# A change to a kernel

A Trainium2 kernel in raw Bass. Each change is traced through the code before it is run; then its result is given, and at the end why.

## The inputs

From the reference program:

~~~python
kernel_name = 'mk_adaln_ffn_d1_seqx_r2_033c92'
~~~

The reference program's inputs, by name, type and shape:

~~~text
x: float32 [32, 128, 2048]
condB_codebook: float32 [32]
L0_cond_weight: float32 [2048, 2048]
L0_cond_scale_log: float32 [2048, 16, 1]
L0_cond_lora_A: float32 [64, 2048]
L0_cond_lora_B: float32 [2048, 64]
L0_ffn_W_base: float32 [2048, 2048]
L0_ffn_b_base: float32 [2048]
L0_ffn_A_w: float32 [16, 2048]
L0_ffn_B_w: float32 [2048, 16]
L0_ffn_router_w: float32 [8, 2048]
L0_ffn_cores: float32 [8, 16, 16]
~~~

## The kernel

This version passes the check below. Parts that the changes do not touch are left out, as marked.

~~~python
import numpy as np
from contextlib import ExitStack
import concourse.bass as bass
import concourse.mybir as mybir
F32 = mybir.dt.float32
F32R = mybir.dt.float32r
I32 = mybir.dt.int32
U8 = mybir.dt.uint8
ALU = mybir.AluOpType
ACT = mybir.ActivationFunctionType
AXX = mybir.AxisListType.X
D = 2048
H = D // 2
NB = 16
NQ = 2 * NB
NT = 32
NE = 8
NR = 16
XW = NE + NR
DX = D + XW
NC = 32
NJ = NC - 1
NP = 7
NV = NJ - NP
NA, MK = NP - 1, NV - 1
# ... lines 26 to 31 stand in the diff
NCH = 5
GROW = float(2.0 ** 100)
FULL = 255.0
NG = len(GROUP)
FIRST = tuple(sum(GROUP[:g]) for g in range(NG + 1))
GC_BEFORE = tuple(NCH * sum(n - 1 for n in GROUP[1:max(g, 1)]) for g in range(NG))
LAST = NG - 1
N0 = GROUP[0]
NMAX = max(GROUP)
NF, FINAL_WHOLE, FINAL_LEVELS = 5, 2, (2, 5, 6)
UNTIL_TOKENS, UNTIL_WEIGHTS = (16, 24, 32), (0, 18, 26, 32)
RAW = 2 * NMAX + 3
HIGH = 2 * NMAX
NM = 5
NS = NB * NCH
RING = 6
AHEAD = 3
ACT_CHUNKS, DVE_CHUNKS = (0, 1, 2), (3, 4)
PER_SLOT = tuple(len(range(p, NT, 3)) for p in range(3))
PER_RING = tuple(len(range(r, NS, RING)) for r in range(RING))
HOME = (2, 2, 0, 0, 1, 1)
GUEST = {4: 2, 5: 0}
GUEST_LAST = {2: 0, 3: 1, 10: 0, 11: 1}
RELEASED = (NS - 4, NS - 2, NS)
QUAD = ((1, 4), (5, 4), (9, 4), (13, 3))
# ... lines 57 to 60 left out
PAIRS = NT // 2
HX = DX // 2
SEG = ((832, HX), (624, 832), (416, 624), (208, 416), (0, 208))
# ... lines 64 to 66 left out
FACTOR = {1: ("A11", 0), 2: ("A12", 1), 3: ("S4", 2), 4: ("A22", 3), 5: ("S1", 4), 6: ("S2", 5), 7: ("S3", 6)}
TARGET = {1: (0, 0), 2: (0, 0), 3: (0, 1), 4: (1, 0), 5: (1, 1), 6: (0, 1), 7: (1, 1)}
ORDER = ((1, 2), (5, 2), (1, 1), (6, 2), (3, 2), (1, 0), (7, 2), (5, 1), (6, 1), (5, 0), (6, 0), (3, 1), (7, 1), (3, 0),
         (7, 0), (2, 2), (2, 1), (2, 0), (4, 2), (4, 1), (4, 0))
NPR = len(ORDER)
# ... lines 72 to 86 stand in the diff
    return next(g for g in range(NG) if FIRST[g] <= b < FIRST[g + 1])
def startup():
# ... lines 89 to 106 left out
class Background:
    def __init__(self):
# ... lines 109 to 115 stand in the diff
            yield ("effect", self.q)
            self.q, self.j = self.q + 1, 0
# ... lines 118 to 121 left out
    def levels(self, until, share, consumed):
        left = NV * (until - self.q) - self.j
        for _ in range(max(0, left - int(self.total * (1 - share)))):
            yield from self.level(consumed)
    def begin(self, until):
        self.total = NV * (until - self.q) - self.j
def weights_of(g, back):
    until = UNTIL_WEIGHTS[g]
# ... lines 130 to 141 left out
def tokens_of(g, back):
    until = UNTIL_TOKENS[g]
    back.begin(until)
    for t in range(NT):
        for c in range(NCH):
            yield ("chunk", g, t, c)
            if c == 2 and t + 2 < NT:
                yield ("x_split", g, t + 2)
# ... lines 150 to 155 stand in the diff
        yield ("copied", n, i)
        yield ("formed", n, i)
    if k == OPERANDS_AT[-1]:
        yield ("lowered", n)
# ... lines 160 to 165 stand in the diff
            yield ("small_factors", s - 8)
        if s in LOW_AT:
# ... lines 168 to 180 left out
        after = {4: (("peak", a),), 5: (("pair_high", p + 1), ("pair_sums", p + 1)), 6: (("weigh", a), ("peak", b)),
                 8: (("weigh", b),), 9: (("turn", a),), 11: (("mix", a),), 12: (("sharpen", a),),
                 13: (("sums_high", p + 1), ("pair_low", p + 1)), 14: (("turn", b),), 15: (("mix", b), ("second", p, 0)),
                 16: (("sharpen", b),), 17: (("second", p, 1), ("first_done", p)),
                 18: (("second", p, 2),), 19: (("second", p, 3),)}
# ... lines 186 to 191 left out
def walk():
    yield from startup()
    back = Background()
# ... lines 195 to 201 stand in the diff
    def __init__(self, nc, ctx):
# ... lines 203 to 205 left out
        raw = [self.space(H * 4) for _ in range(RAW)]
        self.wr = [self.put(f"wr{r}", at, H) for r, at in enumerate(raw)]
        self.wl = [self.put(f"wl{r}", at, H, F32R) for r, at in enumerate(raw)]
        self.wh = [self.take(f"wh{r}", H, F32R) for r in range(HIGH)]
        at_wh = self.top - HIGH * H * 4
        self.lbh = self.put("lbh", at_wh, D, F32R)
        self.lb = self.put("lb", at_wh + 8192, D)
        self.lbl = self.put("lbl", at_wh + 8192, D, F32R)
        self.ds = [self.put(f"ds{k}", at_wh + 16384 + 4096 * k, H) for k in range(NDS)]
        self.la = self.put("la", at_wh + 28672, 640)
        at_g = [self.top + k * 4 * DX for k in (N0 - 1, NMAX + N0 - 1)]
        at_first = self.top
        self.gh = [self.take(f"gh{k}", DX, F32R) for k in range(NMAX)]
        self.gl = [self.take(f"gl{k}", DX, F32R) for k in range(NMAX)]
        at_x = [self.space(NMAX * 512) for _ in range(3)]
        self.xw = [self.put(f"xw{p}", at, NMAX * 128) for p, at in enumerate(at_x)]
        self.xl = [self.put(f"xl{p}", at, NMAX * 128, F32R) for p, at in enumerate(at_x)]
        at_v = self.top + NMAX * 512
        self.xh = [self.take(f"xh{p}", NMAX * 128, F32R) for p in range(3)]
        self.vh = self.put("vh", at_v, H, F32R)
        at_p = [self.space(DX * 4) for _ in range(3)]
        self.part = [self.put(f"part{p}", at, DX) for p, at in enumerate(at_p)]
# ... lines 228 to 242 left out
        self.pp = self.take("pp", H)
        self.tm = [self.take("tm0", H), self.put("tm1", at_v, H)]
        self.mk = [self.take(f"mk{k}", H, U8) for k in range(NM)]
        self.mp = [self.take(f"mp{k}", H, U8) for k in range(2)]
# ... lines 247 to 254 left out
        self.th = self.take("th", NJ)
        self.bj = self.take("bj", NJ)
        self.dj = self.take("dj", NJ)
        self.d0 = self.take("d0", 1)
# ... lines 259 to 264 stand in the diff
        both = [[self.put(f"op{kp}{k}", ops[kp][k], DX, F32R) for k in range(7)] for kp in range(2)]
        self.oh = [[t[:, 0:HX] for t in ts] for ts in both]
        self.ol = [[t[:, HX:DX] for t in ts] for ts in both]
# ... lines 268 to 288 left out
        def bank(name, n=1):
            return ctx.enter_context(nc.psum_tensor(name, [128, n * 512], F32))[:]
        self.acc = bank("acc", 2)
        self.pd = bank("pd")
# ... lines 293 to 298 stand in the diff
        if s in GUEST:
            p = GUEST[s]
            return self.xw[p], self.xl[p], self.xh[p]
        return self.kw[s % RING], self.kl[s % RING], self.kh[s % RING]
    def put(self, name, at, n, dtype=F32, rows=128):
        return self.nc.alloc_sbuf_tensor_at(name, [rows, n], dtype, offset=at)[:]
    def space(self, size):
        at = self.top
        self.top += -(-size // 32) * 32
        return at
    def take(self, name, n, dtype=F32):
        return self.put(name, self.space(n * (1 if dtype is U8 else 4)), n, dtype)
def grouped(t, a):
    return t.rearrange("p (a i) -> p a i", a=a)
def quarter(t, i, j):
    return t[:, 512 * i:512 * (i + 1)].rearrange("p (a j i) -> p a j i", a=2, j=2)[:, :, j, :]
def per_group(t, g0, n):
    return t[:, g0:g0 + n].unsqueeze(2).to_broadcast([128, n, 128])
def width(c):
    return CUT[c + 1] - CUT[c]
def cols(c):
    return slice(CUT[c], CUT[c + 1])
# ... lines 321 to 327 left out
def halves(t):
    return t.rearrange("p (h i) -> p h i", h=2)
def read_before(i):
    same = [j for j in range(NPR) if ORDER[j][1] == ORDER[i][1] and (ORDER[j][0] in (2, 3, 5)) == (ORDER[i][0] in (2, 3, 5))]
    return same[same.index(i) - 1] - (NPR if i == same[0] else 0)
def added_before(i):
    same = [j for j in range(i) if ORDER[j][1] == ORDER[i][1] and TARGET[ORDER[j][0]] == TARGET[ORDER[i][0]]]
# ... lines 335 to 341 left out
def slot_round(g, t):
    return 16 * (g * PER_SLOT[t % 3] + t // 3 + 1)
# ... lines 344 to 346 left out
def wait_consumed(e, S, q):
# ... lines 348 to 352 left out
    else:
        e.wait_ge(S["used"], NS * g)
def wait_final_row(e, S, k):
    if k in (0, 1, 4):
        r = FINAL_ROW + min(k, 2)
# ... lines 358 to 370 stand in the diff
    late += [(q, j) for q in range(2 * N0, NQ) for j in range(5, NV, 3)]
    return dict(zip(late, range(NDELTA)))
DELTA_AT = delta_places()
LAST_DELTA = max(DELTA_AT)
def lora_columns(Q):
    first = 128 * (Q == 0)
# ... lines 377 to 432 left out
    cb, cn, th, dj, sm, u = R.cb, R.cn, R.th, R.dj, R.sm, R.u
# ... lines 434 to 468 left out
def sync_program(e, R, S, io, part, delta, out):
    def raw(q):
# ... lines 471 to 476 stand in the diff
        e.wait_ge(S["lal"], Q)
        if Q == 1:
            e.wait_ge(S["pd"], NARROW)
        e.dma_start(R.la[:, 0:128 * n], io["la"][:, 128 * first:128 * (first + n)]).then_inc(S["la"], 16)
    def delta_out(n):
        ot, p = n % 16, n // 2 % NDS
        first, many = QUAD[n // 16]
# ... lines 484 to 496 left out
        at = r % NB if r < FINAL_ROW + 2 else FINAL_ROW % NB + 4
        e.dma_start(R.rows[r % 3], io["wb"][at]).then_inc(S[f"r{r % 3}"], 16)
    def final_row(k):
        if k >= NF:
            e.wait_ge(S["row"], FINAL_ROW + k - NF + 1)
        e.dma_start(R.fr[k % NF], io["wb"][FINAL_ROW % NB + k]).then_inc(S[f"f{k}"], 16)
    def weight(g, s):
        r, c, t, w = s % RING, s // NB, s % NB, slot_width(g, s)
        if s >= RING:
# ... lines 506 to 516 stand in the diff
        if g == LAST:
            first = 2 * (HX - SEG[c % NCH][1])
            e.dma_start(R.ring(s, True)[0][:, 0:w], io["ws"][t][:, first:first + w]).then_inc(S[f"k{r}"], 16)
# ... lines 520 to 531 stand in the diff
        else:
# ... lines 533 to 540 stand in the diff
            e.wait_ge(S["bw0"], 1)
        if n < 3:
            e.dma_start(R.bw[32 * n:32 * n + NR, :], io["bw"]).then_inc(S["bw"], 16)
        elif n < 5:
            k = 64 * (n - 3) + NR
            e.dma_start(R.bw[k:k + 1, :], io["b"]).then_inc(S["bb"], 16)
        else:
            k = 32 * (n - 5)
            if n == 5:
                e.wait_ge(S["cr0"], 1)
# ... lines 551 to 557 stand in the diff
            e.wait_ge(S["ps"], NPR * (p - 1))
        a, n = FIRST[LAST] * 128, 512
        for k in range(2):
            e.dma_start(R.px[p % 2][:, n * k:n * (k + 1)], io["x"][2 * p + k][:, a:a + n]).then_inc(S[f"xs{p % 2}"], 16)
# ... lines 562 to 599 left out
        row(r)
    for ev in walk():
# ... lines 602 to 608 stand in the diff
                if n % 2:
                    delta_out(n)
# ... lines 611 to 649 left out
        elif what == "chunk":
            g, t, c = at
# ... lines 652 to 667 stand in the diff
            p = at[0]
            if p + 1 < PAIRS:
# ... lines 670 to 680 left out
def tensor_program(e, R, S):
# ... lines 682 to 694 left out
        at, ot = unit_at(n), slice(n % 16 * 128, (n % 16 + 1) * 128)
        first, last = lora_columns(n // 16)
# ... lines 697 to 728 left out
    def final(k):
        b = N0 - 1
        at, kh = slice(k * 128, (k + 1) * 128), R.rh[k % 3]
        for c in range(NCH):
# ... lines 733 to 750 left out
            if k == NB // 2 - 1:
                if own(b, c):
                    done = one(bank, b, c)
                done.then_inc(S["g0"], 1)
        if k < NB // 2 - 1:
            done.then_inc(S["row"], 1)
# ... lines 757 to 763 stand in the diff
            b, v = FIRST[g] + i, c * n + i
            q = 2 * b + h
            bank = R.m[v % NCH]
# ... lines 767 to 779 left out
            if i == n - 1:
                done.then_inc(S["used"], 1)
            elif t == NB - 1:
                done.then_inc(S["gc"], 1)
    def last_slot(s):
        kp, at, t = s // NS, s // NB, s % NB
# ... lines 786 to 791 stand in the diff
            b, v = FIRST[LAST] + 2 * kp + i, 2 * at + i
            q, o = 2 * b + h, b * 128 - HX
            bank = R.m[v % NCH]
# ... lines 795 to 806 left out
            done = e.matmul(bank[:, 0:2 * w], low, kh, start=False, stop=t == NB - 1 and not one)
            if one:
                done = e.matmul(bank[:, w + c0 - a:w + c1 - a], R.idn, R.idn[:, c0 - o:c1 - o], start=False, stop=True)
        done.then_inc(S["used"], 1)
    def product(g, t, c, stop):
# ... lines 812 to 818 stand in the diff
            done = e.matmul(R.m[c][:, 0:w], xl, gh, start=False, stop=stop and k == n - 1)
        return done
    def ready(g, t, c):
        if t == 0:
            n = GROUP[g]
            if g == 0:
# ... lines 825 to 830 stand in the diff
            at = 256 * (int(name[1]) - 1) + 128 * kp
            return R.pxh[s][:, 768 + at:768 + at + 128], R.psl[s][:, at:at + 128]
        low = 512 + 256 * kp + 128 if name == "A22" else at
# ... lines 834 to 845 left out
        bank = chain[r][:, 0:c1 - c0]
# ... lines 847 to 857 left out
        for kp in range(2):
# ... lines 859 to 906 left out
    for ev in walk():
        what, at = ev[0], ev[1:]
# ... lines 909 to 915 left out
        elif what == "slot":
            if at[0] == LAST:
                last_slot(at[1])
            else:
# ... lines 920 to 925 stand in the diff
            second(*at)
# ... lines 927 to 930 left out
def scalar_program(e, R, S):
# ... lines 932 to 946 left out
        at, p, ot, many = unit_at(n), n // 2 % NDS, n % 2 * 128, QUAD[n // 16][1]
# ... lines 948 to 953 left out
    def unit(q, j):
# ... lines 955 to 959 left out
        else:
            if m >= NM:
                e.wait_ge(S["ac"], summed((m - NM) // MK, (m - NM) % MK + 1))
            e.activation(R.mk[m % NM], w, ACT.Identity, bias=R.bj[:, j:j + 1], scale=GROW).then_inc(S["mk"], 1)
        if j in mask_places(q):
            i = mask_places(q).index(j)
            k = NP * q + i
# ... lines 967 to 972 stand in the diff
            e.wait_ge(S["pd"], UNITS)
            e.wait_ge(S["lal"], len(QUAD))
            for p in range(NDS):
# ... lines 976 to 981 stand in the diff
        e.wait_ge(S["we"], 2 * N0)
        e.activation(R.vh[:, at], R.wr[raw_of(2 * N0 - 1)][:, at], ACT.Copy).then_inc(S["vh"], 1)
# ... lines 984 to 988 left out
    def weight(g, s):
        r, w = s % RING, slot_width(g, s)
        e.wait_ge(S[f"k{r}"], k_landed(g, s))
        kw, _, kh = R.ring(s, g == LAST)
        e.activation(kh[:, 0:w], kw[:, 0:w], ACT.Copy).then_inc(S["gh"], 1)
# ... lines 994 to 997 left out
    def chunk_out(g, c):
        n = GROUP[g]
        for i in range(n):
# ... lines 1001 to 1003 left out
            else:
                e.wait_ge(S["used"], NS * (g - 1) + NB * (c + 1))
# ... lines 1006 to 1013 stand in the diff
        e.wait_ge(S["mc"], NCH * t + c + 1)
        e.activation(R.part[t % 3][:, cols(c)], R.m[c][:, 0:width(c)], ACT.Copy).then_inc(S["ea"], 1)
    def low_weights(k):
        at = slice(512 * k, 512 * (k + 1))
# ... lines 1018 to 1024 left out
        kp, (a, z) = n // NCH, SEG[n % NCH]
# ... lines 1026 to 1070 left out
    for ev in walk():
        what, at = ev[0], ev[1:]
# ... lines 1073 to 1103 left out
        elif what == "chunk":
            g, t, c = at
            if g == 0 and (c - 1) in ACT_CHUNKS:
                evacuate(t, c - 1)
# ... lines 1108 to 1113 stand in the diff
            copied(*at)
        elif what == "pair_high":
# ... lines 1116 to 1124 left out
def vector_program(e, R, S):
    def lora_a(Q):
        (c0, c1), lo = lora_columns(Q), slice(64, 128)
# ... lines 1128 to 1145 left out
    for _ in book:
# ... lines 1147 to 1189 left out
        q, at = 2 * N0 - 1, slice(FINAL_WHOLE * 128, H)
# ... lines 1191 to 1196 left out
    def low_part(k, c, bank, count):
        e.wait_ge(S["hi"], count)
        e.tensor_tensor(R.gl[k][:, cols(c)], bank[:, 0:width(c)], R.gh[k][:, cols(c)].bitcast(F32),
                        ALU.subtract).then_inc(S["lo"], 1)
    def evacuate(g, t, c):
        p = R.part[t % 3][:, cols(c)]
        if g == 0 and c in DVE_CHUNKS:
            if t >= 3 and c == DVE_CHUNKS[0]:
# ... lines 1205 to 1215 stand in the diff
        kw, kl, kh = R.ring(s, g == LAST)
        e.tensor_tensor(kl[:, 0:w], kw[:, 0:w], kh[:, 0:w].bitcast(F32),
                        ALU.subtract).then_inc(S["gl"], 1)
    def formed(n, i):
        kp, (c0, c1) = n // NCH, SEG[n % NCH]
# ... lines 1221 to 1224 left out
            e.tensor_tensor(R.ol[kp][k][:, c0:c1], bank, R.oh[kp][k][:, c0:c1].bitcast(F32), ALU.subtract).then_inc(S["ol"], 1)
# ... lines 1226 to 1249 left out
        before = added_before(i)
        if before is not None:
            e.wait_ge(S["rd"], NPR * p + before + 1)
        at = R.pq[k][:, c0:c1]
# ... lines 1254 to 1256 left out
        at = R.pq[pair_part(t)][:, second_cols(u)]
# ... lines 1258 to 1288 left out
    for ev in walk():
        what, at = ev[0], ev[1:]
# ... lines 1291 to 1315 left out
        elif what == "chunk":
# ... lines 1317 to 1319 left out
            elif t:
                evacuate(g, t - 1, NCH - 1)
# ... lines 1322 to 1332 stand in the diff
        elif what == "slot":
            g, s = at
# ... lines 1335 to 1352 left out
def gpsimd_program(e, R, S):
    def normalise(q):
        w, d = R.wr[raw_of(q)], R.dl[q % 2]
        e.wait_ge(S[f"w{raw_of(q)}"], 16 * (q // RAW + 1))
        if q == 1:
            e.wait_ge(S["dl"], NARROW)
        else:
            e.wait_ge(S[f"dq{q % 2}"], 16 * (q // 2))
        e.tensor_tensor(w, w, d, ALU.add).then_inc(S["wg"], 1)
        e.wait_ge(S["wg"], q + 1)
        e.wait_ge(S["es"], SCALE_FIRST if q < 2 else SCALE_READY)
        e.tensor_tensor(grouped(w, 8), grouped(w, 8), per_group(R.rs, 8 * q, 8), ALU.mult).then_inc(S["n"], 1)
# ... lines 1365 to 1367 left out
        e.tensor_scalar(R.pp, R.mp[NP * q % 2], R.dj[:, NV:NV + 1], R.cn[:, 0:1], ALU.mult, ALU.add).then_inc(S["tm"], 1)
    def spare_scaled(q, i):
        k = NP * q + i
        e.wait_ge(S["mp"], k + 1)
        if k == 0:
            e.wait_ge(S["bk"], BOOK_READY)
        if q >= 2 * N0:
            e.wait_ge(S["pp"], NA * q + i - 1)
        elif i in (2, 3):
            e.wait_ge(S["pp"], NA * q + 1)
        elif i > 3:
            e.wait_ge(S["pp"], NA * q + i - 2)
        elif q:
            e.wait_ge(S["pp"], NA * q + i - 1)
        e.tensor_scalar(R.tm[scaled_level(q, i)], R.mp[k % 2], R.dj[:, NV + i:NV + i + 1], 0.0 if i else R.cn[:, 0:1],
                        ALU.mult, ALU.add).then_inc(S["tm"], 1)
    def spare_added(q, i):
# ... lines 1385 to 1393 left out
        first = R.tm[scaled_level(q, 0)] if i == 1 and q < 2 * N0 else R.pp
        e.tensor_tensor(R.pp, first, R.tm[scaled_level(q, i)], ALU.add).then_inc(S["pp"], 1)
    def effective(q):
        w = R.wr[raw_of(q)]
        e.wait_ge(S["cl"], q + 1)
        e.tensor_tensor(grouped(w, 8), grouped(w, 8), per_group(R.sc, 8 * q, 8), ALU.mult).then_inc(S["ws"], 1)
# ... lines 1400 to 1413 stand in the diff
            e.wait_ge(S["th"], 4 * n + i + 1)
            e.tensor_tensor(R.ol[kp][k][:, c0:c1], R.tt[:, 208 * i:208 * i + c1 - c0], R.oh[kp][k][:, c0:c1].bitcast(F32),
                            ALU.subtract).then_inc(S["tl"], 1)
    def pair_sums(p):
        s = p % 2
        a11, a12, a21, a22 = (quarter(R.px[s], k // 2, k % 2) for k in range(4))
        s1, s2, s3, s4 = (grouped(R.ps[s][:, 256 * k:256 * (k + 1)], 2) for k in range(4))
# ... lines 1421 to 1429 left out
        x, xl, xh = R.px[s], R.pxl[s], R.pxh[s]
# ... lines 1431 to 1447 left out
        at = slice(h * H, (h + 1) * H)
# ... lines 1449 to 1453 left out
    for ev in walk():
        what, at = ev[0], ev[1:]
        if what == "unit":
            q, j = at
            if j in SPARE_AT:
# ... lines 1459 to 1465 stand in the diff
                elif i == 0:
# ... lines 1467 to 1472 left out
                else:
# ... lines 1474 to 1480 stand in the diff
        elif what == "effect":
# ... lines 1482 to 1488 left out
        elif what == "split":
            split(*at)
# ... lines 1491 to 1498 stand in the diff
            pair_sums(*at)
        elif what == "pair_low":
            pair_low(*at)
def build(nc, io, out):
    part = nc.dram_tensor("part", [NT, 128, DX], F32, kind="Internal").ap()
    delta = nc.dram_tensor("delta", [NB, 128, D], F32, kind="Internal").ap()
    with ExitStack() as ctx:
        R = Room(nc, ctx)
        S = {name: ctx.enter_context(nc.semaphore(f"s_{name}")) for name in COMPUTE}
# ... lines 1508 to 1548 left out
    io = {k: nc.dram_tensor(f"in_{k}", a.shape, F32, kind="ExternalInput").ap() for k, a in arrays.items()}
# ... lines 1550 to 1553 left out
~~~

## The check

Each version is built for the chip and then run in the instruction-level simulator with its race detector on. The run must end, and the outputs must be finite and agree with the reference within bounds. A version can fail by a data race, a semaphore race, a deadlock, NaN or inf, wrong values, a read of memory that it has not written, or a refusal by the build. The simulator fills memory that was never written with NaN and refuses most reads of bytes that still belong to an earlier tile.

## Change 1, to the kernel above

~~~diff
--- before.py
+++ after.py
@@ -26,6 +26,7 @@
 SPARE_AT = (0, 3, 6, 10, 13, 16, 19)
 FIRST_AT, EARLY_AT = (1, 3, 5, 8, 11, 14, 17), (0, 1, 3, 6, 10, 13, 16)
 NORM_AT, SPLIT_EVERY = 8, 6
+ON_SCALAR = tuple(range(18, 24)) + tuple(range(26, 32))
 GROUP = (4, 4, 4, 4)
 FINAL_ROW = NB * GROUP[0] - NB // 2
 CUT = (0, 384, 768, 1152, 1664, DX)
@@ -72,15 +73,28 @@
 OPERANDS_AT = (1, 2, 3, 4, 5)
 LOW_AT, PAIR_AT = (40, 43, 56, 59), (104, 121)
 SECOND = (506, 4)
+SW = 448
+REST = (HX - SW) // 3 * 2
+MIX = (("prod", 1), ("prod", 2), ("rest", 0, 0), ("prod", 6), ("rest", 0, 1), ("prod", 5), ("rest", 0, 2), ("prod", 7),
+       ("prod", 3), ("rest", 1, 0), ("prod", 4), ("rest", 1, 1), ("rest", 1, 2))
+MIXED = (1, 2)
+MIX_FIRST, MIX_LAST = 1, PAIRS - 2
+NMIX = MIX_LAST - MIX_FIRST + 1
+SUM_SLOT = {4: 0, 6: 1, 5: 2, 3: 3}
+SPARE_RAW = {1: (3, 4, 2), 2: (0, 1, 10)}
+SPLITS = {1: tuple(range(8, 16)), 2: (16, 18, 20, 22, 17, 19, 21, 23), 3: (24, 26, 25, 27, 28, 29, 30, 31)}
+SPLIT_POS = {q: 8 * (g - 1) + k for g, qs in SPLITS.items() for k, q in enumerate(qs)}
+LATE_SPLITS = {20: 28, 24: 29, 28: 30, 32: 31}
 COMPUTE = (
     "es", "bk", "lbh", "lbl", "lah", "lal", "pd", "dl", "wg", "n", "mk", "mp", "ac", "tm", "pp", "cl", "ws", "we", "wh", "wl",
     "row", "fs", "fa", "vh", "vl", "rh", "rl", "g0", "hi", "lo", "used", "gc", "gh", "gl", "xh", "xl", "mc", "ea", "ed",
     "bw0", "bshi", "bs", "cr0", "s1", "s0",     "mx", "nm", "ex", "sm", "rc", "pr", "z", "pz", "zt", "pm", "mh", "ml",
+    "br", "bh", "bl", "qs", "qh", "ql",
     "oh", "ol", "xe", "tt", "th", "tl", "ys", "yh", "yl", "ps", "rd", "lw", "lr",
 )
 LOADS = (
     "sl", "lb0", "lb1", "lb2", "la0", "cb", "id", "la", "ds0", "ds1", "ds2", "dq0", "dq1", *(f"w{r}" for r in range(RAW)), "r0", "r1", "r2", "f2", "f3", "f5", "f6", "f7",
-    *(f"k{r}" for r in range(RING)), "x0", "x1", "x2", "pi0", "pi1", "pi2", "po0", "po1", "po2",
+    *(f"k{r}" for r in range(RING)), "x0", "x1", "x2", "x3", "pi0", "pi1", "pi2", "po0", "po1", "po2",
     *(f"pj{k}" for k in range(5)), *(f"ou{k}" for k in range(5)), "xs0", "xs1", "bw", "bb", "cr",
 )
 def group_of(b):
@@ -109,7 +123,7 @@
         self.q, self.j, self.split = 2 * N0, 1 + len(FINAL_LEVELS), 2 * N0
     def level(self, consumed):
         yield ("unit", self.q, self.j)
-        if self.j % SPLIT_EVERY == SPLIT_EVERY - 1 and (self.q, self.j) > LAST_DELTA:
+        if self.j % SPLIT_EVERY == SPLIT_EVERY - 1 and (self.q, self.j) > LAST_DELTA and self.split < 2 * FIRST[2]:
             yield from self.splits(min(self.q, self.split + 1), consumed)
         self.j += 1
         if self.j == NV:
@@ -150,6 +164,48 @@
             yield from back.levels(until, min(1.0, (NCH * t + c + 1) / (NT * NCH - 7)), 2 * FIRST[g + 1])
     yield from back.splits(2 * FIRST[g + 2], 2 * FIRST[g + 1])
     yield ("close", g)
+def mixed_tokens_of(g, back):
+    until = UNTIL_TOKENS[g]
+    back.begin(until)
+    costs = [unit_columns(u) for u in UNITS_OF[g]]
+    total, passed = sum(costs) - 7 * NCH * width(0), 0
+    for k, u in enumerate(UNITS_OF[g]):
+        p, at = u[0], k - PAIR_FIRST[g][u[0]]
+        yield ("mul", g, k)
+        if at == 0:
+            yield ("fetch", g, p)
+        if p == 0 and at in (0, 1, 2):
+            yield ("spread", g, at)
+        if p == 0 and at in (1, 2, 3, 4):
+            yield ("spread_high", g, at - 1)
+            yield ("spread_low", g, at - 1)
+        if p + 1 < PAIRS:
+            if at == 3:
+                yield ("x_split", g, 2 * p + 2)
+            if at == 4:
+                yield ("x_split", g, 2 * p + 3)
+                yield ("more", g, p)
+            if at == 5 and mixed(p + 1):
+                yield ("token_sums", g, p + 1)
+            if at == 6:
+                yield ("x_low", g, 2 * p + 2)
+            if at == 7:
+                yield ("x_low", g, 2 * p + 3)
+            if at == 9 and mixed(p + 1):
+                yield ("token_sums_high", g, p + 1)
+                yield ("token_sums_low", g, p + 1)
+        elif at < 8:
+            if g + 1 < LAST or at < 4:
+                yield ("split", SPLITS[g + 1][at])
+        if at == (9 if mixed(p) else 5):
+            yield ("half_done", g, p)
+        if p == PAIRS - 1 and at == 6:
+            yield ("next_weights", g)
+        if p == PAIRS - 1 and at == 8:
+            yield ("next_rounded", g)
+        passed += costs[k]
+        yield from back.levels(until, min(1.0, passed / total), 0)
+    yield ("close", g)
 def operand_steps(n, k):
     if k in OPERANDS_AT:
         i = OPERANDS_AT.index(k)
@@ -160,6 +216,10 @@
 def last_weights():
     for s in range(NSL):
         yield ("slot", LAST, s)
+        if s == 4:
+            yield ("cleared",)
+        if s in LATE_SPLITS:
+            yield ("split", LATE_SPLITS[s])
         if s >= NB:
             yield from operand_steps(s // NB - 1, s % NB)
         if 8 <= s < 16:
@@ -195,7 +255,9 @@
     for g in range(NG):
         if g:
             yield from weights_of(g, back)
-        if g < LAST:
+        if g in MIXED:
+            yield from mixed_tokens_of(g, back)
+        elif g < LAST:
             yield from tokens_of(g, back)
     yield from last_tokens()
 class Room:
@@ -259,6 +321,19 @@
         self.sm = self.take("sm", 2)
         assert self.top <= nc.sbuf_usable_end
         self.tmp = self.put("tmp", at_x[0], 1536)
+        self.sum_raw = [self.put(f"tr{k}", at_wh + 3584 * k, 2 * SW) for k in range(4)]
+        self.sum_h = [self.put(f"th{k}", at_wh + 3584 * k, 2 * SW, F32R) for k in range(4)]
+        self.sum_f = [self.put(f"tf{k}", at_wh + 14336 + 3584 * k, 2 * SW) for k in range(4)]
+        self.sum_l = [self.put(f"tl{k}", at_wh + 14336 + 3584 * k, 2 * SW, F32R) for k in range(4)]
+        self.gah = self.put("gah", at_first, NMAX * DX, F32R)
+        self.gal = self.put("gal", at_first + 4 * NMAX * DX, NMAX * DX, F32R)
+        self.sf = self.put("sf", at_wh + 28672, 1024)
+        self.fourth, self.sh, self.sl = {}, {}, {}
+        for g, (x, h, l) in SPARE_RAW.items():
+            self.fourth[g] = (self.put(f"xw3{g}", raw[x], 512), self.put(f"xl3{g}", raw[x], 512, F32R),
+                              self.put(f"xh3{g}", raw[x] + 2048, 512, F32R))
+            self.sh[g] = self.put(f"sh{g}", raw[h], 1024, F32R)
+            self.sl[g] = self.put(f"sl{g}", raw[l], 1024, F32R)
         row, r0 = 4 * DX, raw[0]
         ops = [[at_first + k * row for k in range(7)],
                [at_first + 7 * row, at_dl, at_op, at_op + row, at_op + 2 * row, r0 + 44864, r0 + 44864 + row]]
@@ -293,6 +368,9 @@
         self.m = [bank(f"m{c}") for c in range(NCH)]
         self.pz, self.pm, self.second = self.acc[:, 0:128], self.acc[:, 128:256], (self.acc[:, 512:1024], self.acc[:, 0:512])
         self.chain_a, self.chain_b = (self.m[2], self.m[1], self.pd), (self.m[4], self.m[3], self.m[0])
+    def token(self, g, t):
+        k = x_buffer(g, t)
+        return self.fourth[g] if k == 3 else (self.xw[k], self.xl[k], self.xh[k])
     def ring(self, s, last=False):
         if last and s in GUEST_LAST:
             return self.guest[GUEST_LAST[s]]
@@ -358,13 +436,82 @@
         e.wait_ge(S[f"r{r % 3}"], 16 * (r // 3 + 1))
     else:
         e.wait_ge(S[f"f{k}"], 16)
+def mixed(p):
+    return MIX_FIRST <= p <= MIX_LAST
+def units_of_stage():
+    units = []
+    for p in range(PAIRS):
+        if mixed(p):
+            units += [(p, *u) for u in MIX]
+        else:
+            units += [(p, "chunk", u, c) for u in range(2) for c in range(NCH)]
+    return units
+def unit_columns(u):
+    if u[1] == "prod":
+        return 6 * SW
+    return 12 * (REST if u[1] == "rest" else width(u[3]))
+def unit_bank(u):
+    if u[1] == "chunk":
+        return u[3]
+    if u[1] == "prod":
+        return 1 if u[2] in (2, 3, 5) else 0
+    return 2 + (6 * u[0] + 3 * u[2] + u[3]) % 4
+def unit_tokens(u):
+    if u[1] == "prod":
+        return (TARGET[u[2]][0],), {1: (0,), 2: (0,), 4: (1,)}.get(u[2], ())
+    return (u[2],), (u[2],)
+UNITS_OF = {g: units_of_stage() for g in MIXED}
+PAIR_FIRST = {g: {p: min(k for k, u in enumerate(UNITS_OF[g]) if u[0] == p) for p in range(PAIRS)} for g in MIXED}
+MC_BASE, ED_BASE = [0, NCH * NT], [0, len(DVE_CHUNKS) * NT]
+for _g in MIXED:
+    MC_BASE.append(MC_BASE[-1] + len(UNITS_OF[_g]))
+    ED_BASE.append(ED_BASE[-1] + len(UNITS_OF[_g]))
+def last_unit(g, t, reads):
+    return max(k for k, u in enumerate(UNITS_OF[g]) if u[0] == t // 2 and t % 2 in unit_tokens(u)[reads])
+def first_unit(g, t, reads):
+    return min(k for k, u in enumerate(UNITS_OF[g]) if u[0] == t // 2 and t % 2 in unit_tokens(u)[reads])
+def prod_unit(g, p, n):
+    return PAIR_FIRST[g][p] + MIX.index(("prod", n))
+def multiplied(g, k):
+    return MC_BASE[g] + k + 1
+def added(g, k):
+    return ED_BASE[g] + k + 1
+def bank_before(g, k):
+    return max((j for j in range(k) if unit_bank(UNITS_OF[g][j]) == unit_bank(UNITS_OF[g][k])), default=None)
+def target_before(g, k):
+    p, kind, *at = UNITS_OF[g][k]
+    same = [j for j in range(PAIR_FIRST[g][p], k) if UNITS_OF[g][j][1] == "prod" and TARGET[UNITS_OF[g][j][2]] == TARGET[at[0]]]
+    return max(same, default=None)
+def sums_count(g, p):
+    return NMIX * (g - 1) + p - MIX_FIRST + 1
+def sums_free(g):
+    return multiplied(g, prod_unit(g, MIX_LAST, 3))
+def x_buffer(g, t):
+    return t % 4 if g in MIXED else t % 3
+def x_landed(g, t):
+    if g == 0:
+        return 16 * (t // 3 + 1)
+    k = t % 4
+    return 16 * ((PER_SLOT[k] if k < 3 else 0) + NT // 4 * (g - 1) + t // 4 + 1)
+def x_released(g, k):
+    if g == 0:
+        return NCH * (3 * (PER_SLOT[k] - 1) + k + 1)
+    return multiplied(g, last_unit(g, NT - 4 + k, 1))
+def rest_columns(t, i):
+    if i < 2:
+        return t[:, HX * i + SW:HX * i + SW + REST]
+    return halves(t)[:, :, SW + REST:HX]
+def rest_bank(bank, i):
+    return bank[:, 0:REST] if i < 2 else halves(bank[:, 0:REST])
+def both_blocks(t, i, h):
+    return t.rearrange("p (a i n) -> p a i n", a=2, i=2)[:, :, i, HX * h:HX * h + SW]
 def wait_evacuated(e, S, g, t, c):
-    if g == 0 and c in ACT_CHUNKS:
+    if g in MIXED:
+        e.wait_ge(S["ed"], added(g, PAIR_FIRST[g][t // 2] + NCH * (t % 2) + c))
+    elif c in ACT_CHUNKS:
         e.wait_ge(S["ea"], len(ACT_CHUNKS) * t + ACT_CHUNKS.index(c) + 1)
-    elif g == 0:
+    else:
         e.wait_ge(S["ed"], len(DVE_CHUNKS) * t + DVE_CHUNKS.index(c) + 1)
-    else:
-        e.wait_ge(S["ed"], len(DVE_CHUNKS) * NT + NCH * NT * (g - 1) + NCH * t + c + 1)
 def delta_places():
     late = [(0, j) for j in range(6, 22, 2)] + [(1, j) for j in range(1, 7)] + [(2, 3), (2, 4)]
     late += [(q, j) for q in range(3, 2 * N0) for j in range(3, 7)]
@@ -471,6 +618,8 @@
         b, h = q // 2, q % 2
         if q >= RAW:
             wait_consumed(e, S, q - RAW)
+        if q == 2 * FIRST[LAST]:
+            e.wait_ge(S["mc"], sums_free(1))
         e.dma_start(R.wr[raw_of(q)], io["w"][b][:, h * H:(h + 1) * H]).then_inc(S[f"w{raw_of(q)}"], 16)
     def lora(Q):
         first, n = QUAD[Q]
@@ -506,11 +655,11 @@
             e.wait_ge(S["used"], NS * (g - 1) + s - RING + 1)
         if g == LAST and s in GUEST_LAST:
             if s == 2:
-                e.wait_ge(S["used"], NS * (LAST - 1))
+                e.wait_ge(S["mc"], sums_free(2))
             elif s == 3:
                 e.wait_ge(S["we"], NQ)
         elif s in GUEST:
-            e.wait_ge(S["mc"], NCH * (NT * (g - 1) + 3 * PER_SLOT[GUEST[s]] + GUEST[s] - 2))
+            e.wait_ge(S["mc"], x_released(g - 1, GUEST[s]))
         elif s < RING or first_at_home(g, s):
             p = HOME[r]
             e.wait_ge(S[f"po{p}"], 16 * g * PER_SLOT[p])
@@ -520,12 +669,17 @@
         else:
             e.dma_start(R.ring(s, g == LAST)[0][:, 0:w], io["wb"][t][:, cols(c)]).then_inc(S[f"k{r}"], 16)
     def load_x(g, t):
-        if t >= 3:
-            e.wait_ge(S["mc"], NCH * (NT * g + t - 2))
+        k = x_buffer(g, t)
+        if g == 0 and t >= 3:
+            e.wait_ge(S["mc"], NCH * (t - 2))
+        elif g and t >= 4:
+            e.wait_ge(S["mc"], multiplied(g, last_unit(g, t - 4, 1)))
         elif g:
-            e.wait_ge(S["mc"], NCH * NT * g)
+            e.wait_ge(S["mc"], MC_BASE[g])
+            if k == 3:
+                e.wait_ge(S["used"], NS * g)
         a, n = FIRST[g] * 128, GROUP[g] * 128
-        e.dma_start(R.xw[t % 3][:, 0:n], io["x"][t][:, a:a + n]).then_inc(S[f"x{t % 3}"], 16)
+        e.dma_start(R.token(g, t)[0][:, 0:n], io["x"][t][:, a:a + n]).then_inc(S[f"x{k}"], 16)
     def load_part(g, t):
         if t < 3:
             e.wait_ge(S["used"], NS * (g - 1) + RELEASED[t])
@@ -533,8 +687,11 @@
             e.wait_ge(S[f"po{t % 3}"], slot_round(g, t - 3))
         e.dma_start(R.part[t % 3], part[t]).then_inc(S[f"pi{t % 3}"], 16)
     def store_part(g, t):
-        for c in range(NCH):
-            wait_evacuated(e, S, g, t, c)
+        if g == 0:
+            for c in range(NCH):
+                wait_evacuated(e, S, g, t, c)
+        else:
+            e.wait_ge(S["ed"], added(g, last_unit(g, t, 0)))
         e.dma_start(part[t], R.part[t % 3]).then_inc(S[f"po{t % 3}"], 16)
     def small_factors(n):
         if n == 0:
@@ -551,7 +708,7 @@
             e.dma_start(R.cr[:, k:k + NR], io["cores"]).then_inc(S["cr"], 16)
     def load_pair(p):
         if p == 0:
-            e.wait_ge(S["mc"], NCH * NT * LAST)
+            e.wait_ge(S["mc"], MC_BASE[LAST])
         elif p == 1:
             e.wait_ge(S["used"], NS * (LAST - 1) + NSL)
         else:
@@ -602,7 +759,7 @@
         what, at = ev[0], ev[1:]
         if what == "unit":
             q, j = at
-            if j == 0 and 2 * N0 < q + 1 < NQ:
+            if j == 0 and 2 * N0 < q + 1 < NQ and q + 1 != 2 * FIRST[LAST]:
                 raw(q + 1)
             if at in DELTA_AT:
                 n = DELTA_AT[at]
@@ -652,16 +809,35 @@
             if c == 0:
                 if t + 2 < NT:
                     load_x(g, t + 2)
-                if g and 2 <= t < NT - 1:
-                    load_part(g, t + 1)
                 if t:
                     store_part(g, t - 1)
             if t == NT - 1 and c == 1:
                 for s in range(RING):
                     weight(g + 1, s)
+        elif what == "fetch":
+            g, p = at
+            if p + 1 < PAIRS:
+                load_x(g, 2 * p + 2)
+                load_x(g, 2 * p + 3)
+            if p:
+                store_part(g, 2 * p - 1)
+        elif what == "more":
+            g, p = at
+            if p:
+                load_part(g, 2 * p + 2)
+        elif what == "half_done":
+            g, p = at
+            store_part(g, 2 * p)
+            if p + 1 < PAIRS:
+                load_part(g, 2 * p + 3)
+        elif what == "next_weights":
+            for s in range(RING):
+                weight(at[0] + 1, s)
         elif what == "close":
             if at[0] + 1 < LAST:
                 store_part(at[0], NT - 1)
+            if at[0] == 1:
+                raw(2 * FIRST[LAST])
         elif what == "small_factors":
             small_factors(*at)
         elif what == "pair":
@@ -757,7 +933,9 @@
     def slot(g, s):
         c, t, n = s // NB, s % NB, GROUP[g]
         if s == 0:
-            e.wait_ge(S["wl"], 2 * FIRST[g + 1] - 2 * N0)
+            e.wait_ge(S["wl"], 8 * g if g == 1 else 8 * g - 4)
+        if s == 8:
+            e.wait_ge(S["wl"], 8 * g)
         e.wait_ge(S["gl"], NS * (g - 1) + s + 1)
         h, w = t // 8, width(c)
         for i in range(n):
@@ -786,6 +964,8 @@
         a, z = SEG[at % NCH]
         h, w = t // 8, z - a
         if s == 0:
+            e.wait_ge(S["wl"], NQ - 2 * N0 - 4)
+        if s == NS:
             e.wait_ge(S["wl"], NQ - 2 * N0)
         e.wait_ge(S["gl"], NS * (LAST - 1) + s + 1)
         for i in range(2):
@@ -812,7 +992,7 @@
         n, w = GROUP[g], width(c)
         for k in range(n):
             at = slice(k * 128, (k + 1) * 128)
-            xh, xl = R.xh[t % 3][:, at], R.xl[t % 3][:, at]
+            _, xl, xh = (x[:, at] for x in R.token(g, t))
             gh, gl = R.gh[k][:, cols(c)], R.gl[k][:, cols(c)]
             e.matmul(R.m[c][:, 0:w], xh, gh, start=k == 0, stop=False)
             e.matmul(R.m[c][:, 0:w], xh, gl, start=False, stop=False)
@@ -825,6 +1005,59 @@
                 e.wait_ge(S["lo"], NCH * (n - 1) + c + 1)
             else:
                 e.wait_ge(S["lo"], NCH * FIRST[g] + max(NCH * (n - 1) + c, c * n + n - 1) + 1)
+    def sum_operand(n, kp, low):
+        g_ = R.gl if low else R.gh
+        if n in (1, 2, 3):
+            k, h = ((0, 0), (1, 0), (1, 1))[n - 1]
+            return g_[2 * kp + k][:, HX * h:HX * h + SW]
+        return (R.sum_l if low else R.sum_h)[SUM_SLOT[FACTOR[n][1]]][:, SW * kp:SW * (kp + 1)]
+    def sum_factor(g, p, n, kp):
+        name = FACTOR[n][0]
+        if name[0] == "A":
+            t, at = 2 * p + int(name[1]) - 1, 256 * kp + 128 * (int(name[2]) - 1)
+            _, xl, xh = R.token(g, t)
+            return xh[:, at:at + 128], xl[:, at:at + 128]
+        at = 256 * (int(name[1]) - 1) + 128 * kp
+        return R.sh[g][:, at:at + 128], R.sl[g][:, at:at + 128]
+    def mul(g, k):
+        p, kind, *at = UNITS_OF[g][k]
+        if kind == "chunk":
+            t, c = 2 * p + at[0], at[1]
+            if c == 0:
+                e.wait_ge(S["xl"], NT * g + t + 1)
+            ready(g, t, c)
+        elif k == PAIR_FIRST[g][p]:
+            e.wait_ge(S["xl"], NT * g + 2 * p + 1)
+        elif (kind, *at) == ("rest", 1, 0):
+            e.wait_ge(S["xl"], NT * g + 2 * p + 2)
+        if (kind, *at) == ("prod", 6):
+            e.wait_ge(S["ql"], sums_count(g, p))
+            e.wait_ge(S["bl"], 4 * g)
+        before = bank_before(g, k)
+        if before is not None:
+            e.wait_ge(S["ed"], added(g, before))
+        if kind == "chunk":
+            product(g, t, c, True).then_inc(S["mc"], 1)
+            return
+        bank = (*R.m, R.pd)[unit_bank(UNITS_OF[g][k])]
+        if kind == "prod":
+            n = at[0]
+            for kp in range(2):
+                high, low = sum_factor(g, p, n, kp)
+                oh, ol = sum_operand(n, kp, False), sum_operand(n, kp, True)
+                e.matmul(bank[:, 0:SW], high, oh, start=kp == 0 and n in (1, 2, 5), stop=False, skip_group_check=n in (3, 4, 6, 7))
+                e.matmul(bank[:, 0:SW], high, ol, start=False, stop=False, skip_group_check=n in (3, 4, 6, 7))
+                done = e.matmul(bank[:, 0:SW], low, oh, start=False, stop=kp == 1, skip_group_check=n in (3, 4, 6, 7))
+        else:
+            u, i = at
+            _, xl, xh = R.token(g, 2 * p + u)
+            for b in range(GROUP[g]):
+                r = slice(b * 128, (b + 1) * 128)
+                gh, gl = rest_columns(R.gh[b], i), rest_columns(R.gl[b], i)
+                e.matmul(rest_bank(bank, i), xh[:, r], gh, start=b == 0, stop=False)
+                e.matmul(rest_bank(bank, i), xh[:, r], gl, start=False, stop=False)
+                done = e.matmul(rest_bank(bank, i), xl[:, r], gh, start=False, stop=b == GROUP[g] - 1)
+        done.then_inc(S["mc"], 1)
     def factor(name, kp, s):
         at = {"A11": 256 * kp, "A12": 256 * kp + 128, "A22": 512 + 128 * kp}.get(name)
         if at is None:
@@ -920,6 +1153,8 @@
                 slot(*at)
         elif what == "chunk":
             chunk(*at)
+        elif what == "mul":
+            mul(*at)
         elif what == "prod":
             prod(*at)
         elif what == "second":
@@ -967,6 +1202,12 @@
             if k >= 2:
                 e.wait_ge(S["tm"], k - 1)
             e.activation(R.mp[k % 2], w, ACT.Identity, bias=R.bj[:, NV + i:NV + i + 1], scale=GROW).then_inc(S["mp"], 1)
+            if q in ON_SCALAR and i:
+                e.wait_ge(S["mp"], k + 1)
+                e.wait_ge(S["tm"], k)
+                e.wait_ge(S["pp"], NA * q + i - 1)
+                e.activation(R.tm[0], R.mp[k % 2], ACT.Identity, bias=0.0,
+                             scale=R.dj[:, NV + i:NV + i + 1]).then_inc(S["tm"], 1)
     def split(q):
         e.wait_ge(S["we"], q + 1)
         if q == 2 * N0:
@@ -976,6 +1217,7 @@
                 e.wait_ge(S[f"ds{p}"], 16 * len(range(p, NDELTA // 2, NDS)))
         if q - HIGH >= 2 * N0:
             wait_consumed(e, S, q - HIGH)
+            e.wait_ge(S["mc"], multiplied(q // 8 - 1, prod_unit(q // 8 - 1, MIX_LAST, 4)))
         e.activation(R.wh[high_of(q)], R.wr[raw_of(q)], ACT.Copy).then_inc(S["wh"], 1)
     def final_weights():
         at = slice(FINAL_WHOLE * 128, H)
@@ -1006,8 +1248,19 @@
             e.activation(R.gh[i][:, cols(c)], R.m[v % NCH][:, 0:width(c)], ACT.Copy).then_inc(S["hi"], 1)
     def split_x(g, t):
         n = GROUP[g] * 128
-        e.wait_ge(S[f"x{t % 3}"], slot_round(g, t))
-        e.activation(R.xh[t % 3][:, 0:n], R.xw[t % 3][:, 0:n], ACT.Copy).then_inc(S["xh"], 1)
+        e.wait_ge(S[f"x{x_buffer(g, t)}"], x_landed(g, t))
+        xw, _, xh = R.token(g, t)
+        e.activation(xh[:, 0:n], xw[:, 0:n], ACT.Copy).then_inc(S["xh"], 1)
+    def spread_high(g, k):
+        e.wait_ge(S["br"], 8 * (g - 1) + (3, 5, 6, 8)[k])
+        e.activation(R.sum_h[k], R.sum_f[k], ACT.Copy).then_inc(S["bh"], 1)
+    def token_sums_high(g, p):
+        e.wait_ge(S["qs"], 4 * sums_count(g, p))
+        if p > MIX_FIRST:
+            e.wait_ge(S["mc"], multiplied(g, prod_unit(g, p - 1, 3)))
+        elif g > 1:
+            e.wait_ge(S["used"], NS * g)
+        e.activation(R.sh[g], R.sf, ACT.Copy).then_inc(S["qh"], 1)
     def evacuate(t, c):
         if t >= 3 and c == ACT_CHUNKS[0]:
             e.wait_ge(S[f"po{t % 3}"], slot_round(0, t - 3))
@@ -1108,6 +1361,13 @@
             if t == NT - 1 and c == 3:
                 weight(g + 1, 0)
                 weight(g + 1, 1)
+        elif what == "next_rounded":
+            weight(at[0] + 1, 0)
+            weight(at[0] + 1, 1)
+        elif what == "spread_high":
+            spread_high(*at)
+        elif what == "token_sums_high":
+            token_sums_high(*at)
         elif what == "close":
             weight(at[0] + 1, 2)
         elif what == "copied":
@@ -1205,11 +1465,46 @@
                 e.wait_ge(S[f"po{t % 3}"], slot_round(0, t - 3))
             e.wait_ge(S["mc"], NCH * t + c + 1)
             e.tensor_copy(p, R.m[c][:, 0:width(c)]).then_inc(S["ed"], 1)
-        elif g:
-            if c == 0:
-                e.wait_ge(S[f"pi{t % 3}"], slot_round(g - 1, t))
-            e.wait_ge(S["mc"], NCH * (NT * g + t) + c + 1)
-            e.tensor_tensor(p, R.m[c][:, 0:width(c)], p, ALU.add).then_inc(S["ed"], 1)
+    def mul_added(g, k):
+        p, kind, *at = UNITS_OF[g][k]
+        t = 2 * p + unit_tokens(UNITS_OF[g][k])[0][0]
+        part, bank = R.part[t % 3], (*R.m, R.pd)[unit_bank(UNITS_OF[g][k])]
+        if k == first_unit(g, t, 0):
+            e.wait_ge(S[f"pi{t % 3}"], slot_round(g - 1, t))
+        e.wait_ge(S["mc"], multiplied(g, k))
+        if kind == "chunk":
+            c = at[1]
+            to, of = part[:, cols(c)], bank[:, 0:width(c)]
+        elif kind == "rest":
+            to, of = rest_columns(part, at[1]), rest_bank(bank, at[1])
+        else:
+            first = HX * TARGET[at[0]][1]
+            to, of = part[:, first:first + SW], bank[:, 0:SW]
+            before = target_before(g, k)
+            if before is not None:
+                e.wait_ge(S["ed"], added(g, before))
+        e.tensor_tensor(to, of, to, ALU.add).then_inc(S["ed"], 1)
+    def spread(g, k):
+        br, r, f, n = S["br"], R.sum_raw, R.sum_f, 8 * (g - 1)
+        def rebuilt(to, i, h):
+            e.tensor_tensor(grouped(r[to], 2), both_blocks(R.gah, i, h).bitcast(F32), both_blocks(R.gal, i, h).bitcast(F32),
+                            ALU.add).then_inc(br, 1)
+        if k == 0:
+            e.wait_ge(S["used"], NS * g)
+            e.wait_ge(S["lo"], NCH * FIRST[g + 1])
+            rebuilt(1, 0, 1)
+            rebuilt(0, 0, 0)
+            e.wait_ge(br, n + 2)
+            e.tensor_tensor(f[0], r[1], r[0], ALU.subtract).then_inc(br, 1)
+        elif k == 1:
+            rebuilt(2, 1, 1)
+            e.wait_ge(br, n + 4)
+            e.tensor_tensor(f[1], r[2], r[1], ALU.subtract).then_inc(br, 1)
+            e.tensor_tensor(f[2], r[2], f[0], ALU.subtract).then_inc(br, 1)
+        else:
+            rebuilt(3, 1, 0)
+            e.wait_ge(br, n + 7)
+            e.tensor_tensor(f[3], r[3], f[2], ALU.subtract).then_inc(br, 1)
     def weight(g, s):
         w = slot_width(g, s)
         e.wait_ge(S["gh"], NS * (g - 1) + s + 1)
@@ -1322,11 +1617,23 @@
             if t == NT - 1 and c == 3:
                 weight(g + 1, 0)
                 weight(g + 1, 1)
+        elif what == "mul":
+            if at[1]:
+                mul_added(at[0], at[1] - 1)
+        elif what == "spread":
+            spread(*at)
+        elif what == "next_rounded":
+            weight(at[0] + 1, 0)
+            weight(at[0] + 1, 1)
         elif what == "close":
-            evacuate(at[0], NT - 1, NCH - 1)
+            if at[0]:
+                mul_added(at[0], len(UNITS_OF[at[0]]) - 1)
+            else:
+                evacuate(0, NT - 1, NCH - 1)
             weight(at[0] + 1, 2)
-        elif what == "split" and at[0] == NQ - 1:
+        elif what == "cleared":
             wait_consumed(e, S, RAW * (NQ // RAW) + 1)
+            e.wait_ge(S["mc"], MC_BASE[LAST])
             e.memset(R.bw, 0.0).then_inc(S["bw0"], 1)
             e.wait_ge(S["pd"], UNITS)
             e.memset(R.cr, 0.0).then_inc(S["cr0"], 1)
@@ -1400,14 +1707,37 @@
         e.wait_ge(S["ws"], q + 1)
         e.tensor_tensor(w, w, R.dl[q % 2], ALU.add).then_inc(S["we"], 1)
     def split(q):
-        e.wait_ge(S["wh"], q - 2 * N0 + 1)
+        e.wait_ge(S["wh"], SPLIT_POS[q] + 1)
         e.tensor_tensor(R.wl[raw_of(q)], R.wr[raw_of(q)], R.wh[high_of(q)].bitcast(F32),
                         ALU.subtract).then_inc(S["wl"], 1)
     def split_x(g, t):
-        n = GROUP[g] * 128
+        n, (xw, xl, xh) = GROUP[g] * 128, R.token(g, t)
         e.wait_ge(S["xh"], NT * g + t + 1)
-        e.tensor_tensor(R.xl[t % 3][:, 0:n], R.xw[t % 3][:, 0:n], R.xh[t % 3][:, 0:n].bitcast(F32),
-                        ALU.subtract).then_inc(S["xl"], 1)
+        if mixed(t // 2):
+            e.wait_ge(S["qs"], 4 * sums_count(g, t // 2))
+        e.tensor_tensor(xl[:, 0:n], xw[:, 0:n], xh[:, 0:n].bitcast(F32), ALU.subtract).then_inc(S["xl"], 1)
+    def spread_low(g, k):
+        e.wait_ge(S["bh"], 4 * (g - 1) + k + 1)
+        e.tensor_tensor(R.sum_l[k], R.sum_f[k], R.sum_h[k].bitcast(F32), ALU.subtract).then_inc(S["bl"], 1)
+    def token_sums(g, p):
+        n, x = 4 * (sums_count(g, p) - 1), [R.token(g, t)[0] for t in (2 * p, 2 * p + 1)]
+        a11, a12, a21, a22 = (quarter(x[k // 2], 0, k % 2) for k in range(4))
+        s1, s2, s3, s4 = (grouped(R.sf[:, 256 * k:256 * (k + 1)], 2) for k in range(4))
+        for t in (2 * p, 2 * p + 1):
+            e.wait_ge(S[f"x{x_buffer(g, t)}"], x_landed(g, t))
+        if n:
+            e.wait_ge(S["ql"], n // 4)
+        if p == MIX_FIRST:
+            e.wait_ge(S["used"], NS * g)
+        e.tensor_tensor(s1, a21, a22, ALU.add).then_inc(S["qs"], 1)
+        e.tensor_tensor(s3, a11, a21, ALU.subtract).then_inc(S["qs"], 1)
+        e.wait_ge(S["qs"], n + 1)
+        e.tensor_tensor(s2, s1, a11, ALU.subtract).then_inc(S["qs"], 1)
+        e.wait_ge(S["qs"], n + 3)
+        e.tensor_tensor(s4, a12, s2, ALU.subtract).then_inc(S["qs"], 1)
+    def token_sums_low(g, p):
+        e.wait_ge(S["qh"], sums_count(g, p))
+        e.tensor_tensor(R.sl[g], R.sf, R.sh[g].bitcast(F32), ALU.subtract).then_inc(S["ql"], 1)
     def operands(n):
         kp, (c0, c1) = n // NCH, SEG[n % NCH]
         for i, k in enumerate((4, 6, 5, 3)):
@@ -1459,7 +1789,8 @@
                 i = SPARE_AT.index(j)
                 if q >= 2 * N0:
                     if i:
-                        spare_scaled(q, i)
+                        if q not in ON_SCALAR:
+                            spare_scaled(q, i)
                         spare_added(q, i)
                     elif q > 2 * N0:
                         spare_base(q)
@@ -1474,7 +1805,7 @@
                     if i + 1 < NP:
                         spare_scaled(q, i + 1)
                     spare_added(q, i)
-            if j == NORM_AT and q + 1 < NQ:
+            if j == NORM_AT and q + 1 < NQ and q + 1 != 2 * FIRST[LAST]:
                 normalise(q + 1)
             if at == (0, 11):
                 lora_b(1)
@@ -1491,8 +1822,17 @@
         elif what == "slot":
             if at == (LAST, 20):
                 clear()
-        elif what == "x_split" and at[0]:
+        elif what == "x_split" and at[0] and at[1] < 2 or what == "x_low":
             split_x(*at)
+        elif what == "spread_low":
+            spread_low(*at)
+        elif what == "token_sums":
+            token_sums(*at)
+        elif what == "token_sums_low":
+            token_sums_low(*at)
+        elif what == "close":
+            if at[0] == 1:
+                normalise(2 * FIRST[LAST])
         elif what == "lowered":
             operands(*at)
         elif what == "pair_sums":
~~~

### Trace

1. The hunks in order.
 - Constants add `ON_SCALAR`, `SW`, `REST`, `MIX`, `SPLITS` and semaphores `br bh bl qs qh ql x3`.
 - The walk adds `mixed_tokens_of`, late splits and `cleared`.
 - Room adds views over wh (`sum_raw/sum_h/sum_f/sum_l`, `sf`), over gh/gl (`gah/gal`) and over raw slots (`fourth`, `sh`, `sl`).
 - Helpers renumber `mc` and `ed`.
 - Sync: x loads, part loads and stores, guests, delayed raw 24.
 - Tensor: `mul`, and split `wl` waits.
 - Scalar: `tm` work, `spread_high`, `token_sums_high`.
 - Vector: `mul_added`, `spread`, `cleared`.
 - GpSimd: `spread_low`, `token_sums`, `token_sums_low`, `x_low`.

2. Shapes. DX = 2072, HX = 1036 and REST = 588 // 3 * 2 = 392. Rests 0 and 1 cover columns 448:840 of each half. Rest 2 covers 840:1036 of both halves, 196 * 2 = 392. Each fits a bank. A sum view is 896 * 4 = 3584 bytes: four raw views end at 14336, four f views at 28672, and `sf` ends at 32768, which is the eight wh slots. Nothing new is allocated there.

3. Product algebra. Bank 0 holds P1, then P1+P6, +P7, +P4. Bank 1 holds P2, then restarts with P5, then +P3. The block (0,1) receives P1+P6 and P5+P3; (1,1) receives P1+P6+P7 and P5; (1,0) receives P1+P6+P7+P4. `f[0]` = B12-B11, `f[1]` = B22-B12, `f[2]` = B22-`f[0]`, `f[3]` = B21-`f[2]`, and the signs agree. The Trainium skill's PSUM page says a matmul without first_mm adds where the bit is set. Only products touch banks 0 and 1 within a mixed pair, and each of these products waits on `ed` for its bank's previous reader. The sums are right.

4. Counts. A mixed pair has 13 units, so a stage has 14 * 13 + 20 = 202. MC_BASE is 0, 160, 362, 564 and ED_BASE is 0, 64, 266, 468. `half_done` at unit 9 waits for product 3 at index 8, and the vector queue adds unit 8 during event 9. No cycle appears.

5. Raw slots, with `raw_of(q)` taken as q % 11. Stage 1 keeps q 16..23 in slots 5..10, 0, 1, so 2, 3 and 4 are free. `raw(24)` goes to slot 2 after `sums_free(1)`, product 3 of pair 14, the last reader of `sl`. Could `raw(25)` overwrite `fourth` in slot 3? Sync first passes `store_part(1, 31)`, which waits for stage 1's last `ed`. Stage 2 uses 0, 1, 10 while q 24..31 hold 2..9. The placement of `guest[0]` is in left-out lines, so nothing is claimed about it.

6. Late splits. Slot 0 of stage 2 needs even q first, and SPLITS[2] puts 16, 18, 20, 22 first with wl 12. The last stage needs 24..27 for kp 0 with wl 20, and all 24 at slot 80. Each split waits for product 4 of pair 14, the last reader of the sum operands. These counts fit.

7. `tm` on scalar. Scalar waits `tm` >= k and `pp` >= NA*q+i-1 before writing `tm[0]`. The wait `tm` >= k means the increment to k+1 follows all earlier ones. The exact wait in `spare_added` is left out; the printed part shows no fault.

8. Token sums. Per pair, `qs` rises by 4: s1, s3, then s2 after n+1, s4 after n+3. `sf` is rewritten only after `ql`, which follows scalar's `qh`. `sh` waits for product 3 of the previous pair. `x_low` turns xw into xl after `qs` reaches 4 * count. x3 starts at 16. All are ordered.

9. Spread, first half. Vector with k = 0 performs `rebuilt(1,...)`, `rebuilt(0,...)`, then `f[0]`, giving `br` = n+3. With k = 1: `rebuilt(2,...)` gives n+4, then `f[1]` = r[2]-r[1] gives n+5, then `e.tensor_tensor(f[2], r[2], f[0], ALU.subtract)` gives n+6. With k = 2: r[3] is n+7 and `f[3]`, which reads `f[2]`, is n+8. The waits among vector's own instructions cover each read.

10. Do the overwrites by the rounded copies respect these readers? `sum_h[k]` lies on `sum_raw[k]`. `spread_high` waits 3, 5, 6, 8. r[0] is last read by `f[0]` at 3, r[1] by `f[1]` at 5, r[2] by `f[2]` at 6, r[3] by `f[3]` at 8. These four close.

11. `sum_l[k]` lies on `sum_f[k]`: both are put at `at_wh + 14336 + 3584 * k`. `spread_low` has one wait, `e.wait_ge(S["bh"], 4 * (g - 1) + k + 1)`. For g = 1, k = 0 this is `bh` >= 1. Scalar gives that after `br` >= 3, meaning only that `f[0]` was formed. GpSimd may then write `sum_l[0]` over `f[0]`.

12. Does vector still read `f[0]`? Yes, for `f[2]`, which posts `br` = 6. That lies in `("spread", g, 1)` at unit 1, directly before `spread_high 0` and `spread_low 0` in the walk. The walk orders events within each queue only. Could another wait carry the order? Between `spread(g,1)` and `spread_low(g,0)` the only other event is `spread_high(g,0)`, whose wait is `br` 3. GpSimd's earlier waits concern levels traced before vector's `spread(g,1)`. Vector has only `br` n+4 before `f[2]`, and GpSimd waits on nothing past `f[0]`. The read and the write are unordered.

13. The same for k = 2: `sum_l[2]` waits for `bh` 3, after `br` 6, while `f[3]` reads `f[2]` and posts `br` 8. Background levels between may happen to order it. k = 1 and k = 3 have no later reader of f. The overview page of the Trainium skill says engines run in parallel unless a semaphore stands between them, and unsynchronised access to the same memory is a hazard.

14. Weighing. Steps 2 to 8 show no earlier failure in the printed lines. The pair in steps 11 and 12 is unordered on every schedule, since no wait links `br` 6 to the GpSimd write. If the write lands first, T2 would also be wrong, but the race detector should report the conflict first. The forecast is a data race on the bytes of `sum_f[0]` in stage 1.

Verdict before the run: it fails with a data race (chance of passing: 7 in 100).

### Result

The version read memory that it had not written, or went out of bounds.

~~~text
RuntimeError: Attempt to read data for sbuf tensor gah_177 (id: 134) accessed memory that's potentially conflicting with
  - gh0_86 (line 382, 
~~~

## Trying a fix

The message, cut after `gh0_86`, says that `gah` reads bytes still owned by `gh0`. `gh0` to `gh3` and `gl0` to `gl3` are written through their own tensors. The change lays `gah` and `gal` over them, never writes either, and reads both in `rebuilt`. Tensor `i` + 2a holds block a, so each half must be read from `R.gh[2 * a + i]` and `R.gl[2 * a + i]`. That makes two instructions, hence two `br` increments per rebuild and twelve per stage instead of eight. `gal` has the same slip. The recount also has to cure what steps 11 to 13 found: `sum_l[0]` may land before `f[2]` reads `f[0]`, and `sum_l[2]` before `f[3]`. `spread_high` is recounted anyway, so it can carry that order.

~~~diff
--- before.py
+++ after.py
@@ -326,6 +326,4 @@
         self.sum_f = [self.put(f"tf{k}", at_wh + 14336 + 3584 * k, 2 * SW) for k in range(4)]
         self.sum_l = [self.put(f"tl{k}", at_wh + 14336 + 3584 * k, 2 * SW, F32R) for k in range(4)]
-        self.gah = self.put("gah", at_first, NMAX * DX, F32R)
-        self.gal = self.put("gal", at_first + 4 * NMAX * DX, NMAX * DX, F32R)
         self.sf = self.put("sf", at_wh + 28672, 1024)
         self.fourth, self.sh, self.sl = {}, {}, {}
@@ -504,6 +502,4 @@
 def rest_bank(bank, i):
     return bank[:, 0:REST] if i < 2 else halves(bank[:, 0:REST])
-def both_blocks(t, i, h):
-    return t.rearrange("p (a i n) -> p a i n", a=2, i=2)[:, :, i, HX * h:HX * h + SW]
 def wait_evacuated(e, S, g, t, c):
     if g in MIXED:
@@ -1253,5 +1249,5 @@
         e.activation(xh[:, 0:n], xw[:, 0:n], ACT.Copy).then_inc(S["xh"], 1)
     def spread_high(g, k):
-        e.wait_ge(S["br"], 8 * (g - 1) + (3, 5, 6, 8)[k])
+        e.wait_ge(S["br"], 12 * (g - 1) + (9, 9, 12, 12)[k])
         e.activation(R.sum_h[k], R.sum_f[k], ACT.Copy).then_inc(S["bh"], 1)
     def token_sums_high(g, p):
@@ -1486,8 +1482,10 @@
         e.tensor_tensor(to, of, to, ALU.add).then_inc(S["ed"], 1)
     def spread(g, k):
-        br, r, f, n = S["br"], R.sum_raw, R.sum_f, 8 * (g - 1)
+        br, r, f, n = S["br"], R.sum_raw, R.sum_f, 12 * (g - 1)
         def rebuilt(to, i, h):
-            e.tensor_tensor(grouped(r[to], 2), both_blocks(R.gah, i, h).bitcast(F32), both_blocks(R.gal, i, h).bitcast(F32),
-                            ALU.add).then_inc(br, 1)
+            for a in range(2):
+                at = slice(HX * h, HX * h + SW)
+                e.tensor_tensor(r[to][:, SW * a:SW * (a + 1)], R.gh[2 * a + i][:, at].bitcast(F32),
+                                R.gl[2 * a + i][:, at].bitcast(F32), ALU.add).then_inc(br, 1)
         if k == 0:
             e.wait_ge(S["used"], NS * g)
@@ -1495,14 +1493,14 @@
             rebuilt(1, 0, 1)
             rebuilt(0, 0, 0)
-            e.wait_ge(br, n + 2)
+            e.wait_ge(br, n + 4)
             e.tensor_tensor(f[0], r[1], r[0], ALU.subtract).then_inc(br, 1)
         elif k == 1:
             rebuilt(2, 1, 1)
-            e.wait_ge(br, n + 4)
+            e.wait_ge(br, n + 7)
             e.tensor_tensor(f[1], r[2], r[1], ALU.subtract).then_inc(br, 1)
             e.tensor_tensor(f[2], r[2], f[0], ALU.subtract).then_inc(br, 1)
         else:
             rebuilt(3, 1, 0)
-            e.wait_ge(br, n + 7)
+            e.wait_ge(br, n + 11)
             e.tensor_tensor(f[3], r[3], f[2], ALU.subtract).then_inc(br, 1)
     def weight(g, s):
~~~

Every rebuild now reads the tensors that were written. `br` reaches 5, 9 and 12 after the three spreads, so the waits 4, 7 and 11 cover the operands, and 9, 9, 12, 12 put both late readers before the rounded copies. Each of these spreads stands earlier in the walk than its waiter, so no cycle arises. The risk is a fault hidden behind the first one, such as the shared `tm` count, whose wait in `spare_added` is left out. Chance of passing: 72 in 100.

The patched version passed the check.

The run confirms that the version passes with both changes together; it was not run on a chip. Reading through `R.gh` and `R.gl` fetches the bytes that `gah` and `gal` addressed, so that part only satisfies the check. By the printed waits the new `br` counts in `spread_high` cure the race of steps 11 to 13; no run tested them alone. `spread_high` 0 waits for 9 though its own copy needs only 5; a wait in `spread_low` would also do.

## Why change 1 failed

The rule is the check's own: most reads of bytes that still belong to another tensor are refused, even where the address is exact. Before the change, rounded blocks were read through the tensors that had been written, as in `R.gh[k][:, cols(c)]`.

The addresses were correct. One row is 4 * 2072 = 8288 bytes, which is 259 * 32, so `space` adds no padding, and four rows make 33152 bytes, exactly `4 * NMAX * DX`. The waits on `used` and `lo` precede the first read. By the code's arithmetic this read alone would not harm a chip (not run). The race on the sums is a separate matter.

The trace in hindsight. Step 9 is right about the order of vector's own instructions, but it stopped short. It closed the `br` counts inside `spread` with "The waits among vector's own instructions cover each read" and never asked under which tensor name the inputs of `rebuilt` had been written. Step 2 added up the wh views but passed over `gah` and `gal`, the new views meant to read data produced under older names. The `put("gah", at_first, ...)` line beside `self.take(f"gh{k}", DX, F32R)` showed it.

Step 14 found no earlier failure, yet `rebuilt(1, 0, 1)` is the first read in `spread`, ahead of `f[0]` and of any `spread_low`. Its forecasts that the race detector would report first, and that the run would end in a data race on `sum_f[0]`, were therefore wrong.

The second fault, in steps 11 to 13, stands by the printed waits. The patched version closes both pairs in `spread_high`, whose `bh` increments `spread_low` waits for. The message does not reach that race, and its effect was not run. By the overview page's warning on unsynchronised access, it is a real hazard on a chip.

To carry over. When a change adds an `alloc_sbuf_tensor_at` view over live data, check that each byte it reads was last written through that same tensor, or through slices of it, even where addresses and waits are exact.
